# A change to a kernel

A Trainium2 kernel in raw Bass. Each change is traced through the code before it is run; then its result is given, and at the end why.

## The inputs

From the reference program:

~~~python
kernel_name = 'mk_conv_seq_d2_conv_nchw256_258f44'
~~~

The reference program's inputs, by name, type and shape:

~~~text
x: float32 [4, 256, 64, 64]
L0_conv_theta_w: float32 [128, 256]
L0_conv_theta_b: float32 [128]
L0_conv_phi_w: float32 [128, 256]
L0_conv_phi_b: float32 [128]
L0_conv_g_w: float32 [128, 256]
L0_conv_g_b: float32 [128]
L0_conv_w_w: float32 [256, 128]
L0_conv_w_b: float32 [256]
L0_conv_gamma: float32 [256]
L0_conv_beta: float32 [256]
L1_conv_theta_w: float32 [32, 256]
L1_conv_theta_b: float32 [32]
L1_conv_phi_w: float32 [32, 256]
L1_conv_phi_b: float32 [32]
L1_conv_g_w: float32 [128, 256]
L1_conv_g_b: float32 [128]
L1_conv_out_w: float32 [256, 128]
L1_conv_out_b: float32 [256]
L1_conv_gamma: float32 [1]
~~~

## The kernel

This version passes the check below. Parts that the changes do not touch are left out, as marked.

~~~python
from contextlib import ExitStack
import concourse.bass as bass
from concourse import mybir
F32 = mybir.dt.float32
F32R = mybir.dt.float32r
ALU = mybir.AluOpType
ACT = mybir.ActivationFunctionType
AX = mybir.AxisListType
P = 128
B, C, HW = 4, 256, 4096
W_IMG = 64
KT = C // P
CH = 512
NC = HW // CH
NP = B * NC
TL = CH // P
J = HW // 4
JC = J // P
D = C // 8
DV = C // 2
W1 = 2 * D + DV
PCH = CH // 4
NS = NP * TL
LEAD = 11
AHEAD = 2 * TL
LAG = 2
# ... lines 27 to 44 stand in the diff
STAGES = 7
def nonlocal_then_attention(nc, xT_in, x, wpgT, wt, wtT, wwT, ww, ew, woT, bgB, cols, eye, out):
    with ExitStack() as ctx:
        def sb(name, shape, dt=F32):
# ... lines 49 to 66 stand in the diff
        gpool = sb("gpool", [P, GPRING, PCH])
        graw = sb("graw", [P, PCH])
        gT = sb("gT", [P, 2, 2, JC, DV], F32R)
        tp = sb("tp", [2 * D, CH])
# ... lines 71 to 75 left out
        oh = sb("oh", [P, CH], F32R)
        ol = sb("ol", [P, CH], F32R)
        ostage = sb("ostage", [P, KT, CH])
# ... lines 79 to 85 stand in the diff
        nmax = sb("nmax", [P, 2, TL])
        den = sb("den", [P, 2, TL])
        lnden = sb("lnden", [P, TL])
        shift = sb("shift", [P, TL])
        shift_r = sb("shift_r", [P, TL], F32R)
# ... lines 91 to 97 stand in the diff
        scr_w = nc.dram_tensor("scr_w", [2, P, W_SET], F32)
        xin = [sem(f"xin{i}") for i in range(XRING)]
        consts = sem("consts")
        tr_hi = sem("tr_hi")
        tr_lo = sem("tr_lo")
# ... lines 103 to 106 left out
        gram_mm = sem("gram_mm")
# ... lines 108 to 117 left out
        bias_mm = sem("bias_mm")
        bias_ev = sem("bias_ev")
        w_mm = sem("w_mm")
        w_sum = sem("w_sum")
# ... lines 122 to 133 stand in the diff
        phi_pool = sem("phi_pool")
        phi_hi = sem("phi_hi")
# ... lines 136 to 139 left out
        g_mm = sem("g_mm")
        g_raw = sem("g_raw")
        g_bias = sem("g_bias")
        gt_mm = sem("gt_mm")
        gt_hi = sem("gt_hi")
        gt_lo = sem("gt_lo")
        wo_done = sem("wo_done")
# ... lines 147 to 156 left out
        sh_mm = sem("sh_mm")
        sh_ev = sem("sh_ev")
# ... lines 159 to 167 left out
        y_mm = sem("y_mm")
        y_ev = sem("y_ev")
        stored = sem("stored")
        x_v = x.rearrange("b (k p) n -> b p k n", p=P)
        xT_v = xT_in.rearrange("b (c p t) k -> b c p t k", c=NC, p=P)
        out_v = out.rearrange("b (k p) n -> b p k n", p=P)
# ... lines 174 to 180 stand in the diff
        wt_s, wwT_s, wo_s, bgB_s = cst(O_WT, 256), cst(O_WWT, 256), cst(O_WO, 256), cst(O_BGB, P)
        e_s, t1_s, vt_s, evt_s, mrep_s = (kk(mid(o, n)) for o, n in ((O_E, 512), (O_T1, 256), (O_VT, 256), (O_EVT, 256), (O_MREP, 256)))
        gb_s, mn_s, f_s, tsum_s = mid(O_GB, P), mid(O_MN, P), mid(O_F, P), mid(O_TSUM, C)
# ... lines 184 to 189 left out
        def s1_s(b):
            return mid(O_S1 + 512 * (b % 2), 512)
        def hl_s(b):
# ... lines 193 to 207 stand in the diff
            for n in range(NP):
                b, c = divmod(n, NC)
                if n >= XRING:
                    m = n - XRING
                    sp.wait_ge(tr_lo, m + 1)
                    if c in POOL_CHUNKS:
                        sp.wait_ge(acc_done, NC * (m // NC) + c + 1)
# ... lines 215 to 220 stand in the diff
                    sp.wait_ge(xs_lo, p - 1)
                sp.dma_start(xstage[:, p % 2], x_v[b, :, :, c * CH:(c + 1) * CH]).then_inc(xst[p % 2], 16)
            def save_tp(p):
                b, c = divmod(p, NC)
                sp.wait_ge(th_lo, p + 1)
                sp.dma_start(scr_theta[p, 0:D], tph[0:D].bitcast(F32)).then_inc(tp_saved, 16)
                sp.dma_start(scr_theta[p, D:2 * D], tpl[0:D].bitcast(F32)).then_inc(tp_saved, 16)
                sp.wait_ge(phi_lo, p + 1)
                sp.dma_start(scr_phi[b, 0, :, c * PCH:(c + 1) * PCH], phh[D:2 * D].bitcast(F32)).then_inc(tp_saved, 16)
                sp.dma_start(scr_phi[b, 1, :, c * PCH:(c + 1) * PCH], phl[D:2 * D].bitcast(F32)).then_inc(tp_saved, 16)
            def load_theta(m):
                if m >= TH4:
                    sp.wait_ge(e2_mm, TL * (m - TH4 + 1))
                sp.wait_ge(tp_saved, 64 * (m + 1))
                sp.dma_start(theta4[0:2 * D, m % TH4].bitcast(F32), scr_theta[m]).then_inc(th4[m % TH4], 16)
                sp.dma_start(theta4[2 * D:3 * D, m % TH4].bitcast(F32), scr_theta[m, 0:D]).then_inc(th4[m % TH4], 16)
            def load_phi(b):
                sp.wait_ge(tp_saved, 64 * NC * (b + 1))
                if b >= 2:
                    sp.wait_ge(e2_mm, TL * NC * (b - 1))
                for q in range(3):
                    sp.dma_start(phi4[D * q:D * (q + 1), b % 2].bitcast(F32), scr_phi[b, q // 2]).then_inc(ph4, 16)
            def row_shift(m):
                sp.wait_ge(sh_ev, m + 1)
                sp.dma_start(scr_shift[m], shiftT[:]).then_inc(sh_saved, 16)
                sp.wait_ge(sh_saved, 16 * (m + 1))
                sp.dma_start(theta4[3 * D:3 * D + 2, m % TH4].bitcast(F32),
                             scr_shift[m].rearrange("(h r) n -> h (r n)", h=2)).then_inc(sh_row[m % TH4], 16)
            load_x(0)
            load_x(1)
            for p in range(LEAD):
                load_x(p + 2)
                save_tp(p)
                if p == 5:
                    sp.wait_ge(w_lo, B)
                    sp.dma_start(scr_w.rearrange("a p n -> p a n"),
                                 ptf[:, 0:2 * W_SET].bitcast(F32).rearrange("p (a n) -> p a n", a=2)).then_inc(w_saved, 16)
            load_phi(0)
            for m in range(3):
                load_theta(m)
# ... lines 261 to 286 stand in the diff
            nc.gpsimd.memset(smc(S_ONE), 1.0 / HW).then_inc(ones_set, 1)
            pool.wait_ge(ones_set, 1)
            nc.gpsimd.memset(phi4[3 * D:3 * D + 2].bitcast(F32), 1.0).then_inc(one_rows, 1)
            pool.wait_ge(one_rows, 1)
            for n in range(NP):
                b, c = divmod(n, NC)
                if c == 1:
                    pool.wait_ge(xin[(n - 1) % XRING], 16 * ((n - 1) // XRING + 1))
                    pool.wait_ge(xin[n % XRING], 16 * (n // XRING + 1))
                    if b >= 2:
                        pool.wait_ge(tsum, b - 1)
                    nc.gpsimd.tensor_tensor(acc(b), xt_in[:, (n - 1) % XRING], xt_in[:, n % XRING], ALU.add).then_inc(acc_done, 2)
                elif c in POOL_CHUNKS and c > 1:
                    pool.wait_ge(xin[n % XRING], 16 * (n // XRING + 1))
                    pool.wait_ge(acc_done, NC * b + (2 if c == 3 else c if c != 6 else 5))
# ... lines 302 to 313 stand in the diff
                nc.gpsimd.tensor_scalar(tph[0:D], tp[0:D], 1.0, 1.0, ALU.mult, ALU.mult).then_inc(th_hi, 1)
            def theta_lo(p):
                pool.wait_ge(th_hi, p + 1)
                nc.gpsimd.tensor_tensor(tpl[0:D], tp[0:D], tph[0:D], ALU.subtract).then_inc(th_lo, 1)
            def bias_g(p):
                pool.wait_ge(g_raw, p + 1)
                if p >= GPRING:
                    pool.wait_ge(gt_mm, p - GPRING + 1)
                b = p // NC
                nc.gpsimd.tensor_scalar(gpool[:, p % GPRING], graw[:], smc(S_BG + b), 0.0, ALU.add, ALU.add).then_inc(g_bias, 1)
            def probs_hi(s):
                pool.wait_ge(ex2, s + 1)
                if s >= 2:
                    pool.wait_ge(pv_mm, s - 1)
# ... lines 328 to 361 stand in the diff
                    act.wait_ge(mid_ev, STAGES * (b - 2) + 1)
                for m in range(KT):
                    ins = nc.scalar.activation(kk(hl_s(b))[:, m], psum[:, 4 + 2 * (b % 2) + m, 256:512], ACT.Copy, scale=1.0 / HW)
# ... lines 365 to 398 stand in the diff
                if p >= 1:
                    act.wait_ge(th_lo, p)
# ... lines 401 to 412 stand in the diff
                if r == 0 and m >= 2:
                    act.wait_ge(ln_done, m - 1)
                nc.scalar.activation(psum[:, B_E1:B_E1 + 2], psum[:, B_E1:B_E1 + 2], ACT.Exp, bias=nmax[:, m % 2, r:r + 1],
                                     accum_out=den[:, m % 2, r:r + 1]).then_inc(ex1, 1)
                if r == TL - 1:
                    act.wait_ge(ex1, e + 1)
                    if m >= 1:
                        act.wait_ge(sh_all, m)
                    nc.scalar.activation(lnden[:], den[:, m % 2], ACT.Ln).then_inc(ln_done, 1)
            def exponent2(s):
# ... lines 423 to 425 left out
                nc.scalar.activation(expT[:, s % 2], psum[:, B_E2:B_E2 + 2], ACT.Exp).then_inc(ex2, 1)
            def attn_hi(t):
                act.wait_ge(pv_mm, TL * (t + 1))
                if t >= 1:
                    act.wait_ge(y_mm, KT * t)
                nc.scalar.copy(oh[:], psum[:, B_O]).then_inc(o_hi, 1)
            act.wait_ge(variance, 1)
            nc.scalar.activation(smc(S_RT, 2), smc(S_VAR, 2), ACT.Sqrt).then_inc(root, 1)
            nc.scalar.add_instruction(mybir.InstLoadActFuncSet(name=nc.get_next_instruction_name(), act_func_set_id=EXP_LN_SET))
            split_hi(0)
# ... lines 436 to 467 stand in the diff
                nc.tensor.matmul(o, wh, vh, start=start, stop=False)
                nc.tensor.matmul(o, wl, vh, start=False, stop=False)
                return nc.tensor.matmul(o, wh, vl, start=False, stop=stop)
            def gram(n):
                b, c = divmod(n, NC)
                pe.wait_ge(tr_lo, n + 1)
                if c == 0 and b >= 2:
# ... lines 475 to 482 stand in the diff
                o, o2 = psum[:, 2 * (i % 2)], psum[:, 2 * (i % 2) + 1]
                if i == 0:
                    pe.wait_ge(consts, 16 * N_CONST)
# ... lines 486 to 536 left out
            for m in range(KT):
                nc.tensor.transpose(psum[:, B_E1, m * P:(m + 1) * P], sw_s[:, m], ident[:])
# ... lines 539 to 550 stand in the diff
                else:
                    pe.wait_ge(w_sum, b)
# ... lines 553 to 614 stand in the diff
                if r == 0:
                    pe.wait_ge(th4[m % TH4], 32 * (m // TH4 + 1))
                    if m % NC == 0:
                        pe.wait_ge(ph4, 48 * (b + 1))
                if e >= 1:
                    pe.wait_ge(ex1, e)
                else:
                    pe.wait_ge(w_sum, B)
                for h in range(2):
                    ins = nc.tensor.matmul(psum[:, B_E1 + h], theta4[0:3 * D, m % TH4, r * P:(r + 1) * P],
                                           phi4[0:3 * D, b % 2, h * CH:(h + 1) * CH], start=True, stop=True)
                ins.then_inc(e1_mm, 1)
            def energies2(s):
# ... lines 628 to 631 left out
                if s >= 1:
# ... lines 633 to 638 stand in the diff
                ins.then_inc(e2_mm, 1)
            def attend(s):
# ... lines 641 to 643 left out
                if q == 0:
                    if t >= 1:
                        pe.wait_ge(o_lo, t)
                    if t % NC == 0:
                        pe.wait_ge(gt_lo, NC * (b + 1))
                for jj in range(2):
                    ins = split_product(psum[:, B_O], gT[:, b % 2, 0, 2 * q + jj], gT[:, b % 2, 1, 2 * q + jj],
# ... lines 651 to 703 stand in the diff
            steps = [0]
# ... lines 705 to 713 left out
            def pixel_sum(b):
# ... lines 715 to 718 left out
                nc.vector.tensor_reduce(tsum_s, acc(b).rearrange("p t c -> p c t"), AX.X, ALU.add).then_inc(tsum, 1)
            def image_result(b, stage):
# ... lines 721 to 726 stand in the diff
                        ts(mrep_s[:, k], ident[:], 0.0, smc(S_M + 2 * b + k), ALU.mult, ALU.add)
                    ins = tt(mid(O_E, 512), o2, s1_s(b), ALU.add)
# ... lines 729 to 744 left out
                else:
                    for m in range(KT):
                        ins = nc.vector.tensor_tensor_reduce(out=ef[:, O_JUNK + m * P:O_JUNK + (m + 1) * P], in0=o[:, m * P:(m + 1) * P],
# ... lines 748 to 758 stand in the diff
                    gram_sum(b - 1)
# ... lines 760 to 762 left out
                if c == DVE_CHUNKS[1]:
                    m = n - DVE_CHUNKS[1] + DVE_CHUNKS[0]
                    tt(dacc_s, xt_in[:, m % XRING], xt_in[:, n % XRING], ALU.add).then_inc(dacc, 1)
# ... lines 766 to 813 left out
            cp(su_s, psum[:, B_E1, 0:EW]).then_inc(su_ev, 1)
            def weight_sum(b):
                dve.wait_ge(w_mm, b + 1)
                tt(t32(b).rearrange("p (k n) -> p k n", k=KT), psum[:, B_E1:B_E1 + 2, 0:EW], ew_s, ALU.add).then_inc(w_sum, 1)
            def weight_lo(b):
                dve.wait_ge(w_hi, b + 1)
                ta, tb = kk(wmid(b, W_TA, KT * P)), kk(wmid(b, W_TB, KT * P))
# ... lines 821 to 829 stand in the diff
            then(ts(mid(O_GWO, C), wo_s, vc[:, V_G:V_G + 1], None, ALU.mult))
            then(cp(woh[:], mid(O_GWO, C)))
# ... lines 832 to 838 stand in the diff
                    dve.wait_ge(tp_saved, 64 * p)
                nc.vector.tensor_reduce(phip[D:2 * D].rearrange("p (r c) -> p r c", c=W_IMG // 2),
# ... lines 841 to 843 left out
                cp(phh[D:2 * D], phip[D:2 * D]).then_inc(phi_hi, 1)
                dve.wait_ge(phi_hi, p + 1)
                tt(phl[D:2 * D], phip[D:2 * D], phh[D:2 * D], ALU.subtract).then_inc(phi_lo, 1)
            def pool_g(p):
                dve.wait_ge(g_mm, p + 1)
# ... lines 849 to 864 stand in the diff
                if m >= 2 and r == 0:
                    dve.wait_ge(ex1, TL * (m - 1))
                    dve.wait_ge(sh_all, m - 1)
                nc.vector.tensor_reduce(nmax[:, m % 2, r:r + 1], psum[:, B_E1:B_E1 + 2], AX.XY, ALU.max, negate=True).then_inc(mx, 1)
            def make_shift(m):
                dve.wait_ge(ln_done, m + 1)
                tt(shift[:], nmax[:, m % 2], lnden[:], ALU.subtract).then_inc(sh_all, 1)
                dve.wait_ge(sh_all, m + 1)
                cp(shift_r[:], shift[:]).then_inc(sh_hi, 1)
                dve.wait_ge(sh_hi, m + 1)
                if m >= 1:
                    dve.wait_ge(sh_mm, m)
                cp(shift2[:, 0], shift_r[:])
                tt(shift2[:, 1], shift[:], shift_r[:], ALU.subtract).then_inc(sh_two, 1)
            def shift_out(m):
# ... lines 880 to 939 stand in the diff
    from concourse.bass_utils import run_bass_kernel_spmd
# ... lines 941 to 955 left out
        "wpgT": tiles(np.concatenate([a("L0_conv_phi_w"), a("L0_conv_g_w")]).T),
        "wt": a("L0_conv_theta_w"),
        "wtT": tiles(a("L0_conv_theta_w").T),
        "wwT": np.ascontiguousarray(a("L0_conv_w_w").T),
        "ww": tiles(a("L0_conv_w_w")),
        "ew": tiles(np.concatenate([np.eye(C, dtype=f), w1T], 1)),
# ... lines 962 to 975 left out
~~~

## The check

Each version is built for the chip and then run in the instruction-level simulator with its race detector on. The run must end, and the outputs must be finite and agree with the reference within bounds. A version can fail by a data race, a semaphore race, a deadlock, NaN or inf, wrong values, a read of memory that it has not written, or a refusal by the build. The simulator fills memory that was never written with NaN and refuses most reads of bytes that still belong to an earlier tile. The race detector takes semaphore waits and drains, with what follows from them, as order. Queue order serves between TensorE's matmuls and transposes, except in the row-tile case below; on another engine it does not order a compute instruction's write after an earlier compute instruction's read, whatever the distance. It also counts as data races, when nothing orders them, two engines on one PSUM bank and 32-partition quadrant, reads included; two matmuls from different row tiles of one tiling mode into one bank and quadrant; and two Pool instructions in which different Q7 cores both read or both write the same 16 partitions, the cores being counted from each operand's start partition. A wait on an engine's compute instruction covers its earlier compute instructions. Most reads of SBUF or PSUM bytes last written under another tensor's name are refused, padding included.

## Change 1, to the kernel above

~~~diff
--- before.py
+++ after.py
@@ -27,18 +27,21 @@
 BN_EPS = 1e-5
 EXP_LN_SET = 6
 XRING = 8
-X1RING = 16
-GPRING = 5
+XTR = 4
+XSR = LEAD + 2
+GPRING = 4
 TH4 = 4
-O_ACC, O_DACC, O_TSUM, O_S1, O_HL = 8192, 10240, 11264, 11520, 12544
-O_E, O_T1, O_GB, O_MN, O_VT, O_EVT, O_F, O_MREP, O_END = \
-    13568, 14080, 14336, 14464, 14592, 14848, 15104, 15232, 15488
-O_T32, O_GWO = 8192, 10240
+O_ACC, O_DACC, O_TSUM, O_S1, O_HL = 12288, 14336, 15360, 15616, 16640
+O_E, O_T1, O_GB, O_MN, O_VT, O_EVT, O_F, O_MREP, O_CST = \
+    17664, 18176, 18432, 18560, 18688, 18944, 19200, 19328, 19584
+O_T32, O_GWO = 12288, 14336
+O_WPG, O_WT, O_WTT, O_WWT, O_WW, O_EW, O_WO, O_BGB, O_END = \
+    [O_CST + o for o in (0, 512, 768, 1024, 1280, 1536, 2432, 2688, 2816)]
 O_V, O_SU, O_SW, O_JUNK = 0, 1040, 1488, 1744
-O_WPG, O_WT, O_WTT, O_WWT, O_WW, O_EW, O_WO, O_BGB, O_CEND = 0, 512, 768, 1024, 1280, 1536, 2432, 2688, 2816
 EW = C + W1
 XG = C + DV
-W_H, W_L, W_TA, W_TB, W_SET = 0, KT * XG, 2 * KT * XG, 2 * KT * XG + KT * P, 2 * KT * XG + 2 * KT * P
+W_XH, W_XL, W_GH, W_GL, W_TA, W_TB, W_SET = 0, KT * C, 2 * KT * C, 2 * KT * C + KT * DV, 2 * KT * XG, 2 * KT * XG + KT * P, 2 * KT * XG + 2 * KT * P
+W_X = W_GH
 S_M, S_TB, S_Q, S_CW, S_WB, S_CB, S_MU, S_DEV, S_VAR, S_S, S_D, S_FB, S_BT, S_BG, S_GB, S_RT, S_AM, S_ONE, S_W = \
     0, 8, 16, 24, 40, 48, 56, 58, 66, 68, 70, 78, 86, 90, 94, 96, 98, 106, 107
 V_BT, V_WB, V_GAM, V_BETA, V_BO, V_BTP, V_BG, V_G, V_BP, V_W = 0, 1, 3, 5, 7, 9, 10, 11, 12, 13
@@ -49,18 +52,18 @@
             return ctx.enter_context(nc.sbuf_tensor(name, shape, dt))
         def sem(name):
             return ctx.enter_context(nc.semaphore(name))
-        with nc.sbuf_tensor("first", [P, X1RING * KT * CH], F32) as first:
+        with nc.sbuf_tensor("first", [P, XSR * 2 * KT * CH], F32) as first:
             pass
-        x1f = sb("x1f", [P, X1RING * KT * CH])
-        x1 = x1f[:, :].rearrange("p (s k n) -> p s k n", s=X1RING, k=KT)
-        xt_in = first[:, :].rearrange("p (s t c) -> p s t c", s=X1RING, t=TL)
+        with nc.sbuf_tensor("first_r", [P, XSR * 2 * KT * CH], F32R) as first_r:
+            pass
+        xs = sb("xs", [P, XSR, 2, KT, CH], F32R)
+        xt_in = first[:, 0:XRING * KT * CH].rearrange("p (s t c) -> p s t c", s=XRING, t=TL)
         xstage = sb("xstage", [P, 2, KT, CH])
-        xsf = sb("xsf", [P, 2 * 2 * KT * CH], F32R)
-        xs = xsf[:, :].rearrange("p (a h k n) -> p a h k n", a=2, h=2, k=KT)
-        xT = xsf[:, :].rearrange("p (a t h c) -> p a t h c", a=2, t=TL, h=2)
         ef = sb("ef", [P, 2 * 2 * CH])
         expT = ef[:, :].rearrange("p (a j n) -> p a j n", a=2, j=2)
         ptf = sb("ptf", [P, 2 * 2 * 2 * CH], F32R)
+        xT_half = [m.rearrange("p (a t h c) -> p a t h c", a=2, t=TL, h=2)
+                   for m in (ptf[:, :], first_r[:, XRING * KT * CH:XRING * KT * CH + 2 * 2 * KT * CH])]
         pT = ptf[:, :].rearrange("p (a h j n) -> p a h j n", a=2, h=2, j=2)
         theta4 = sb("theta4", [P, TH4, CH], F32R)
         phi4 = sb("phi4", [P, 2, J], F32R)
@@ -79,7 +82,6 @@
         wset = sb("wset", [P, 2, W_SET], F32R)
         woh = sb("woh", [P, C], F32R)
         wol = sb("wol", [P, C], F32R)
-        cf = sb("cf", [P, O_CEND])
         ident = sb("ident", [P, P])
         sm = sb("sm", [P, S_W])
         vc = sb("vc", [P, V_W])
@@ -91,7 +93,7 @@
         shift2 = sb("shift2", [P, 2, TL])
         shiftT = sb("shiftT", [2 * TL, P])
         psum = ctx.enter_context(nc.psum_tensor("psum", [P, 8, 512], F32))
-        B_E2, B_E1, B_O, B_X1, B_TG, B_Y = 0, 2, 4, 5, 6, 7
+        B_E2, B_E1, B_O, B_TG, B_Y = 0, 2, 4, 5, 6
         scr_theta = nc.dram_tensor("scr_theta", [NP, 2 * D, CH], F32)
         scr_phi = nc.dram_tensor("scr_phi", [B, 2, D, J], F32)
         scr_shift = nc.dram_tensor("scr_shift", [NP, 2 * TL, P], F32)
@@ -122,12 +124,12 @@
         w_hi = sem("w_hi")
         w_lo = sem("w_lo")
         w_saved = sem("w_saved")
-        w_back = sem("w_back")
+        wx_back = sem("wx_back")
+        wp_back = sem("wp_back")
         xst = [sem(f"xst{i}") for i in range(2)]
         xs_hi = sem("xs_hi")
         xs_lo = sem("xs_lo")
-        x1_mm = sem("x1_mm")
-        x1_ev = sem("x1_ev")
+        xp_mm = sem("xp_mm")
         th_mm = sem("th_mm")
         th_half = sem("th_half")
         th_sum = sem("th_sum")
@@ -174,7 +176,7 @@
         def mid(off, n):
             return first[:, off:off + n]
         def cst(off, n):
-            return cf[:, off:off + n]
+            return first[:, off:off + n]
         def kk(ap):
             return ap.rearrange("p (k n) -> p k n", k=KT)
         wpg_s, wtT_s, ww_s, ew_s = kk(cst(O_WPG, 512)), kk(cst(O_WTT, 256)), kk(cst(O_WW, 256)), kk(cst(O_EW, KT * EW))
@@ -193,15 +195,28 @@
             return mid(O_HL + 512 * (b % 2), 512)
         def t32(b):
             return mid(O_T32 + KT * EW * (b % 2), KT * EW)
+        def xT(n):
+            return xT_half[n % XTR // 2][:, n % 2]
         def smc(off, n=1, parts=P):
             return sm[0:parts, off:off + n]
         def wmid(b, off, n):
             if b < 2:
                 return wset[:, b, off:off + n]
             return ptf[:, (b - 2) * W_SET + off:(b - 2) * W_SET + off + n]
-        N_CONST = 10
+        const_loads = ((ident[:], eye), (vc[:], cols), (cst(O_WPG, 512), wpgT), (cst(O_WTT, 256), wtT), (cst(O_BGB, P), bgB),
+                       (cst(O_WT, 256), wt), (cst(O_WWT, 256), wwT), (cst(O_WW, 256), ww), (cst(O_EW, KT * EW), ew),
+                       (cst(O_WO, 256), woT))
+        N_CONST = len(const_loads)
         POOL_CHUNKS = (0, 1, 3, 4, 6, 7)
         DVE_CHUNKS = (2, 5)
+        def theta_bank(p):
+            return B_TG if p >= LEAD else B_E2 + p % 2
+        def g_bank(p):
+            return B_TG if p >= LEAD else B_Y + p % 2
+        def early(p):
+            first = NC + 1
+            each = AHEAD // (LEAD - first)
+            return range(each * (p - first), each * (p - first + 1)) if p >= first else range(0)
         block = ctx.enter_context(nc.Block())
         @block.sync
         def _(sp):
@@ -215,6 +230,8 @@
                     else:
                         sp.wait_ge(dacc, m // NC + 1)
                 sp.dma_start(xt_in[:, n % XRING], xT_v[b, c]).then_inc(xin[n % XRING], 16)
+                if n >= 2 and n - 2 < N_CONST:
+                    sp.dma_start(*const_loads[n - 2]).then_inc(consts, 16)
             def load_x(p):
                 b, c = divmod(p, NC)
                 if p >= 2:
@@ -261,26 +278,28 @@
             row_shift(0)
             for t in range(NP + 2):
                 p = t + LEAD
+                if t >= 2:
+                    b, c = divmod(t - 2, NC)
+                    sp.wait_ge(y_ev, KT * (t - 1))
+                    sp.dma_start(out_v[b, :, :, c * CH:(c + 1) * CH], ostage[:]).then_inc(stored, 16)
                 if p + 2 < NP:
                     load_x(p + 2)
                 if t + 3 < NP:
                     if (t + 3) % NC == 0:
                         load_phi((t + 3) // NC)
                     load_theta(t + 3)
+                for b in (2, 3):
+                    if t == (0 if b == 2 else NC * (b - 1) - LEAD + 1):
+                        sp.wait_ge(w_saved, 16)
+                        sp.wait_ge(g_mm, NC * (b - 1))
+                        sp.dma_start(wset[:, b % 2, W_X:W_SET].bitcast(F32), scr_w[b - 2, :, W_X:W_SET]).then_inc(wp_back, 16)
+                    if t == NC * (b - 1) + 1:
+                        sp.wait_ge(xp_mm, KT * NC * (b - 1))
+                        sp.dma_start(wset[:, b % 2, 0:W_X].bitcast(F32), scr_w[b - 2, :, 0:W_X]).then_inc(wx_back, 16)
                 if t + 1 < NP:
                     row_shift(t + 1)
                 if p < NP:
                     save_tp(p)
-                for b in (2, 3):
-                    if t == (0 if b == 2 else NC * (b - 1) - LEAD + 1):
-                        sp.wait_ge(w_saved, 16)
-                        sp.wait_ge(g_mm, NC * (b - 1))
-                        sp.wait_ge(x1_mm, KT * NC * (b - 1))
-                        sp.dma_start(wset[:, b % 2].bitcast(F32), scr_w[b - 2]).then_inc(w_back, 16)
-                if 1 <= t <= NP:
-                    b, c = divmod(t - 1, NC)
-                    sp.wait_ge(y_ev, KT * t)
-                    sp.dma_start(out_v[b, :, :, c * CH:(c + 1) * CH], ostage[:]).then_inc(stored, 16)
             sp.wait_ge(stored, 16 * NP)
         @block.gpsimd
         def _(pool):
@@ -302,12 +321,13 @@
                     nc.gpsimd.tensor_tensor(acc(b), acc(b), xt_in[:, n % XRING], ALU.add).then_inc(acc_done, 2 if c - 1 in DVE_CHUNKS else 1)
             def split_hi(p):
                 pool.wait_ge(xst[p % 2], 16 * (p // 2 + 1))
-                pool.wait_ge(g_mm, p - 1)
-                pool.wait_ge(x1_mm, KT * (p - 1))
-                nc.gpsimd.tensor_scalar(xs[:, p % 2, 0], xstage[:, p % 2], 1.0, 1.0, ALU.mult, ALU.mult).then_inc(xs_hi, 1)
+                if p >= XSR:
+                    pool.wait_ge(xp_mm, KT * (p - XSR + 1))
+                nc.gpsimd.tensor_scalar(xs[:, p % XSR, 0], xstage[:, p % 2], 1.0, 1.0, ALU.mult, ALU.mult).then_inc(xs_hi, 1)
             def split_lo(p):
                 pool.wait_ge(xs_hi, p + 1)
-                nc.gpsimd.tensor_tensor(xs[:, p % 2, 1], xstage[:, p % 2], xs[:, p % 2, 0], ALU.subtract).then_inc(xs_lo, 1)
+                pool.wait_ge(xs_lo, p)
+                nc.gpsimd.tensor_tensor(xs[:, p % XSR, 1], xstage[:, p % 2], xs[:, p % XSR, 0], ALU.subtract).then_inc(xs_lo, 1)
             def theta_hi(p):
                 pool.wait_ge(th_sum, p + 1)
                 pool.wait_ge(tp_saved, 64 * p)
@@ -328,34 +348,26 @@
                 if s == 0:
                     pool.wait_ge(w_saved, 16)
                 nc.gpsimd.tensor_scalar(pT[:, s % 2, 0], expT[:, s % 2], 1.0, 1.0, ALU.mult, ALU.mult).then_inc(pt_hi, 1)
-            split_lo(0)
             for p in range(LEAD):
-                if p + 1 < LEAD:
-                    split_lo(p + 1)
-                else:
-                    split_hi(p + 1)
-                    split_lo(p + 1)
                 theta_lo(p)
                 bias_g(p)
+            split_hi(LEAD)
+            split_lo(LEAD)
             for s in range(NS):
                 t, q = divmod(s, TL)
                 p = t + LEAD
                 probs_hi(s)
-                if q == 0 and p + 1 < NP:
+                if q == 0 and 1 <= t and p - 1 < NP:
+                    bias_g(p - 1)
+                if q == 2 and p + 1 < NP:
                     split_hi(p + 1)
-                if q == 1 and p + 1 < NP:
-                    split_lo(p + 1)
-                if q == 2 and p < NP:
+                if q == 3 and p < NP:
                     theta_hi(p)
                     theta_lo(p)
-                if q == 3 and p < NP:
-                    bias_g(p)
+                if q == 3 and p + 1 < NP:
+                    split_lo(p + 1)
         @block.scalar
         def _(act):
-            for dst, src in ((ident[:], eye), (cst(O_WPG, 512), wpgT), (cst(O_WT, 256), wt), (cst(O_WTT, 256), wtT),
-                             (cst(O_WWT, 256), wwT), (cst(O_WW, 256), ww), (cst(O_EW, KT * EW), ew), (cst(O_WO, 256), woT),
-                             (cst(O_BGB, P), bgB), (vc[:], cols)):
-                act.dma_start(dst, src).then_inc(consts, 16)
             def gram_out(b):
                 act.wait_ge(gram_mm, NC * (b + 1))
                 if b >= 2:
@@ -365,34 +377,32 @@
                 ins.then_inc(gram_hl, 1)
             for n in range(NP):
                 act.wait_ge(xin[n % XRING], 16 * (n // XRING + 1))
-                if n >= 2:
-                    act.wait_ge(gram_mm, n - 1)
-                nc.scalar.copy(xT[:, n % 2, :, 0], xt_in[:, n % XRING]).then_inc(tr_hi, 1)
+                if n >= XTR:
+                    act.wait_ge(gram_mm, n - XTR + 1)
+                nc.scalar.copy(xT(n)[:, :, 0], xt_in[:, n % XRING]).then_inc(tr_hi, 1)
                 if n % NC == 0 and n > 0:
                     gram_out(n // NC - 1)
             gram_out(B - 1)
             def split_hi(p):
                 act.wait_ge(xst[p % 2], 16 * (p // 2 + 1))
-                if p >= 2:
-                    act.wait_ge(g_mm, p - 1)
-                    act.wait_ge(x1_mm, KT * (p - 1))
-                else:
+                if p < 2:
                     act.wait_ge(gram_mm, NP)
-                nc.scalar.copy(xs[:, p % 2, 0], xstage[:, p % 2]).then_inc(xs_hi, 1)
+                if p == 6:
+                    act.wait_ge(w_lo, B)
+                    act.wait_ge(wo_done, 1)
+                nc.scalar.copy(xs[:, p % XSR, 0], xstage[:, p % 2]).then_inc(xs_hi, 1)
             def theta_hi(p):
                 act.wait_ge(th_sum, p + 1)
                 if p >= 1:
                     act.wait_ge(tp_saved, 64 * p)
                 nc.scalar.copy(tph[0:D], tp[0:D]).then_inc(th_hi, 1)
-            def x1_out(p, m):
-                b = p // NC
-                act.wait_ge(x1_mm, KT * p + m + 1)
-                if p >= X1RING:
-                    act.wait_ge(y_ev, KT * (p - X1RING) + KT)
-                if p == 8 and m == 0:
-                    act.wait_ge(w_lo, B)
-                nc.scalar.activation(x1[:, p % X1RING, m], psum[:, B_X1], ACT.Identity,
-                                     bias=smc(S_FB + 2 * b + m)).then_inc(x1_ev, 1)
+            def y_out(t, m):
+                b = t // NC
+                act.wait_ge(y_mm, KT * t + m + 1)
+                if m == 0 and t >= 1:
+                    act.wait_ge(stored, 16 * t)
+                nc.scalar.activation(ostage[:, m], psum[:, B_Y + m], ACT.Identity,
+                                     bias=smc(S_FB + 2 * b + m)).then_inc(y_ev, 1)
             def theta_out(p):
                 b = p // NC
                 act.wait_ge(th_mm, p + 1)
@@ -401,12 +411,13 @@
                     act.wait_ge(phi_pool, p)
                 else:
                     act.wait_ge(bias_ev, 1)
-                nc.scalar.activation(tp[:], psum[0:2 * D, B_TG], ACT.Identity,
+                nc.scalar.activation(tp[:], psum[0:2 * D, theta_bank(p)], ACT.Identity,
                                      bias=smc(S_BT + b, 1, 2 * D)).then_inc(th_half, 1)
             def weight_hi(b):
                 act.wait_ge(w_sum, b + 1)
                 nc.scalar.copy(kk(wmid(b, W_TA, KT * P))[:, :, 0:2 * D], kk(t32(b))[:, :, XG:EW])
-                nc.scalar.copy(kk(wmid(b, W_H, KT * XG)), kk(t32(b))[:, :, 0:XG]).then_inc(w_hi, 1)
+                nc.scalar.copy(kk(wmid(b, W_GH, KT * DV)), kk(t32(b))[:, :, C:XG])
+                nc.scalar.copy(kk(wmid(b, W_XH, KT * C)), kk(t32(b))[:, :, 0:C]).then_inc(w_hi, 1)
             def exponent1(e):
                 m, r = divmod(e, TL)
                 act.wait_ge(mx, e + 1)
@@ -436,32 +447,29 @@
             weight_hi(0)
             split_hi(1)
             for p in range(LEAD):
-                x1_out(p, 0)
                 if 1 <= p < B:
                     weight_hi(p)
                 theta_out(p)
                 theta_hi(p)
-                x1_out(p, 1)
                 if p + 2 < LEAD:
                     split_hi(p + 2)
-            for e in range(AHEAD - 1):
-                exponent1(e)
-            for s in range(NS + LAG + 1):
+                for e in early(p):
+                    exponent1(e)
+            for s in range(NS + LAG + 4):
                 t, q = divmod(s, TL)
                 p = t + LEAD
                 if s < NS:
                     exponent2(s)
-                if s + AHEAD - 1 < NS:
-                    exponent1(s + AHEAD - 1)
-                if q == 1 and t >= 1:
+                if q == 1 and 1 <= t <= NP:
                     attn_hi(t - 1)
-                if p < NP:
-                    if q == 0:
-                        x1_out(p, 0)
-                    if q == 1:
-                        theta_out(p)
-                    if q == 3:
-                        x1_out(p, 1)
+                if s + AHEAD < NS:
+                    exponent1(s + AHEAD)
+                if q == 2 and p < NP:
+                    theta_out(p)
+                if q == 3 and 1 <= t <= NP:
+                    y_out(t - 1, 0)
+                if q == 0 and 2 <= t <= NP + 1:
+                    y_out(t - 2, 1)
         @block.tensor
         def _(pe):
             def split_product(o, wh, wl, vh, vl, start, stop):
@@ -475,8 +483,8 @@
                     pe.wait_ge(gram_ev, b - 1)
                 for t in range(TL):
                     for m in range(KT):
-                        ins = nc.tensor.matmul(psum[:, 4 + 2 * (b % 2) + m], xT[:, n % 2, t, 0, m * P:(m + 1) * P],
-                                               xT[:, n % 2, t], start=(c == 0 and t == 0), stop=(c == NC - 1 and t == TL - 1))
+                        ins = nc.tensor.matmul(psum[:, 4 + 2 * (b % 2) + m], xT(n)[:, t, 0, m * P:(m + 1) * P],
+                                               xT(n)[:, t], start=(c == 0 and t == 0), stop=(c == NC - 1 and t == TL - 1))
                 ins.then_inc(gram_mm, 1)
             def image_product(b, stage):
                 i = STAGES * b + stage
@@ -539,12 +547,13 @@
             for m in range(KT):
                 ins = nc.tensor.matmul(psum[:, B_E1, C:EW], sw_s[:, m], ew_s[:, m, C:EW], start=(m == 0), stop=(m == KT - 1))
             ins.then_inc(su_mm, 1)
-            for b in range(B):
+            def bias_product():
+                d_v = smc(S_D, 2 * B).rearrange("p (b m) -> p b m", m=2)
                 for m in range(KT):
-                    nc.tensor.matmul(psum[0:2 * D, B_Y, b:b + 1], ew_s[:, m, XG:EW], smc(S_D + 2 * b + m), start=(m == 0), stop=(m == KT - 1))
+                    nc.tensor.matmul(psum[0:2 * D, B_Y, 0:B], ew_s[:, m, XG:EW], d_v[:, :, m], start=(m == 0), stop=(m == KT - 1))
                 for m in range(KT):
-                    ins = nc.tensor.matmul(psum[:, B_Y, B + b:B + b + 1], ew_s[:, m, C:XG], smc(S_D + 2 * b + m), start=(m == 0), stop=(m == KT - 1))
-            ins.then_inc(bias_mm, 1)
+                    ins = nc.tensor.matmul(psum[:, B_Y, B:2 * B], ew_s[:, m, C:XG], d_v[:, :, m], start=(m == 0), stop=(m == KT - 1))
+                ins.then_inc(bias_mm, 1)
             def weight_product(b):
                 if b == 0:
                     pe.wait_ge(su_ev, 1)
@@ -553,62 +562,53 @@
                 for m in range(KT):
                     ins = nc.tensor.matmul(psum[:, B_E1 + m, 0:EW], v_s(b)[:, m * P:(m + 1) * P], su_s, start=True, stop=True)
                 ins.then_inc(w_mm, 1)
-            def weights(b, part, k, lo, hi):
-                return wset[:, b % 2, part + k * XG + lo:part + k * XG + hi]
-            def ready(p):
+            def project_theta(p, shifts=0):
+                b = p // NC
                 pe.wait_ge(xs_lo, p + 1)
                 if p % NC == 0:
-                    b = p // NC
                     if b < 2:
                         pe.wait_ge(w_lo, b + 1)
                     else:
-                        pe.wait_ge(w_back, 16 * (b - 1))
-            def project_x1(p, m):
-                b = p // NC
-                if m == 0:
-                    ready(p)
-                if KT * p + m >= 1:
-                    pe.wait_ge(x1_ev, KT * p + m)
+                        pe.wait_ge(wp_back, 16 * (b - 1))
+                if p >= LEAD:
+                    pe.wait_ge(sh_ev, shifts)
+                elif p >= 2:
+                    pe.wait_ge(th_sum, p - 1)
+                o, w, x = psum[:, theta_bank(p)], wset[:, b % 2], xs[:, p % XSR]
                 for k in range(KT):
-                    ins = split_product(psum[:, B_X1], weights(b, W_H, k, m * P, (m + 1) * P), weights(b, W_L, k, m * P, (m + 1) * P),
-                                        xs[:, p % 2, 0, k], xs[:, p % 2, 1, k], k == 0, k == KT - 1)
-                ins.then_inc(x1_mm, 1)
-            def project_theta(p):
-                b = p // NC
-                if p >= 1:
-                    pe.wait_ge(g_raw, p)
-                for k in range(KT):
-                    nc.tensor.matmul(psum[:, B_TG], wset[:, b % 2, W_TA + k * P:W_TA + (k + 1) * P],
-                                     xs[:, p % 2, 0, k], start=(k == 0), stop=False)
-                    ins = nc.tensor.matmul(psum[:, B_TG], wset[:, b % 2, W_TB + k * P:W_TB + (k + 1) * P], xs[:, p % 2, 1, k],
-                                           start=False, stop=(k == KT - 1))
+                    nc.tensor.matmul(o, w[:, W_TA + k * P:W_TA + (k + 1) * P], x[:, 0, k], start=(k == 0), stop=False)
+                    ins = nc.tensor.matmul(o, w[:, W_TB + k * P:W_TB + (k + 1) * P], x[:, 1, k], start=False, stop=(k == KT - 1))
                 ins.then_inc(th_mm, 1)
             def project_g(p):
                 b = p // NC
-                pe.wait_ge(th_sum, p + 1)
+                if p >= LEAD:
+                    pe.wait_ge(th_sum, p + 1)
+                elif p >= 2:
+                    pe.wait_ge(g_raw, p - 1)
+                elif p == 0:
+                    pe.wait_ge(bias_ev, 1)
+                o, w, x = psum[:, g_bank(p)], wset[:, b % 2], xs[:, p % XSR]
                 for k in range(KT):
-                    ins = split_product(psum[:, B_TG], weights(b, W_H, k, C, XG), weights(b, W_L, k, C, XG),
-                                        xs[:, p % 2, 0, k], xs[:, p % 2, 1, k], k == 0, k == KT - 1)
+                    ins = split_product(o, w[:, W_GH + k * DV:W_GH + (k + 1) * DV], w[:, W_GL + k * DV:W_GL + (k + 1) * DV],
+                                        x[:, 0, k], x[:, 1, k], k == 0, k == KT - 1)
                 ins.then_inc(g_mm, 1)
-            def turn_g(p, outs, shifts):
+            def turn_g(p, gs, shifts):
                 pe.wait_ge(g_bias, p + 1)
                 if p >= 1:
                     pe.wait_ge(gt_lo, p)
-                else:
-                    pe.wait_ge(bias_ev, 1)
-                if outs > 0:
-                    pe.wait_ge(y_ev, outs)
+                if gs > 0:
+                    pe.wait_ge(g_raw, gs)
                 if shifts > 0:
                     pe.wait_ge(sh_ev, shifts)
-                nc.tensor.transpose(psum[:, B_Y, 0:P], gpool[:, p % GPRING], ident[:]).then_inc(gt_mm, 1)
-            def turned(t):
-                return min(t + NC, NP)
-            def turn_shift(m, outs, gs):
+                nc.tensor.transpose(psum[:, B_TG, 0:P], gpool[:, p % GPRING], ident[:]).then_inc(gt_mm, 1)
+            def turn_shift(m, turned, gs):
                 pe.wait_ge(sh_two, m + 1)
-                pe.wait_ge(gt_lo, gs)
-                if outs > 0:
-                    pe.wait_ge(y_ev, outs)
-                nc.tensor.transpose(psum[0:2 * TL, B_Y, 0:P], shift2[:].rearrange("p h r -> p (h r)"), ident[:]).then_inc(sh_mm, 1)
+                pe.wait_ge(gt_lo, turned)
+                if gs > 0:
+                    pe.wait_ge(g_raw, gs)
+                if m >= 1:
+                    pe.wait_ge(sh_ev, m)
+                nc.tensor.transpose(psum[0:2 * TL, B_TG, 0:P], shift2[:].rearrange("p h r -> p (h r)"), ident[:]).then_inc(sh_mm, 1)
             def energies1(e):
                 m, r = divmod(e, TL)
                 b = m // NC
@@ -633,6 +633,7 @@
                     pe.wait_ge(ex2, s)
                 else:
                     pe.wait_ge(one_rows, 1)
+                    pe.wait_ge(th_sum, LEAD)
                 for jj in range(2):
                     ins = nc.tensor.matmul(psum[:, B_E2 + jj], phi4[0:3 * D + 2, b % 2, (2 * q + jj) * P:(2 * q + jj + 1) * P],
                                            theta4[0:3 * D + 2, t % TH4], start=True, stop=True)
@@ -651,53 +652,63 @@
                                         pT[:, s % 2, 0, jj], pT[:, s % 2, 1, jj],
                                         q == 0 and jj == 0, q == TL - 1 and jj == 1)
                 ins.then_inc(pv_mm, 1)
+            def x1_part(t, m):
+                b = t // NC
+                if t % NC == 0 and m == 0:
+                    if b < 2:
+                        pe.wait_ge(w_lo, b + 1)
+                    else:
+                        pe.wait_ge(wx_back, 16 * (b - 1))
+                if t >= 1:
+                    pe.wait_ge(y_ev, KT * (t - 1) + m + 1)
+                elif m == 0:
+                    pe.wait_ge(g_raw, LEAD)
+                w, x = wset[:, b % 2], xs[:, t % XSR]
+                for k in range(KT):
+                    cols = slice(k * C + m * P, k * C + (m + 1) * P)
+                    ins = split_product(psum[:, B_Y + m], w[:, W_XH:W_XL][:, cols], w[:, W_XL:W_GH][:, cols],
+                                        x[:, 0, k], x[:, 1, k], k == 0, False)
+                ins.then_inc(xp_mm, 1)
             def convolve(t, m):
                 pe.wait_ge(o_lo, t + 1)
-                if KT * t + m >= 1:
-                    pe.wait_ge(y_ev, KT * t + m)
-                pe.wait_ge(gt_lo, turned(t + 1))
-                pe.wait_ge(sh_ev, min(t + 3, NP))
                 if t == 0 and m == 0:
                     pe.wait_ge(wo_done, 1)
-                split_product(psum[:, B_Y], woh[:, m * P:(m + 1) * P], wol[:, m * P:(m + 1) * P], oh[:], ol[:],
-                              True, True).then_inc(y_mm, 1)
+                split_product(psum[:, B_Y + m], woh[:, m * P:(m + 1) * P], wol[:, m * P:(m + 1) * P], oh[:], ol[:],
+                              False, True).then_inc(y_mm, 1)
             weight_product(0)
+            bias_product()
             for p in range(LEAD):
-                project_x1(p, 0)
+                project_theta(p)
                 if 1 <= p < B:
                     weight_product(p)
-                project_theta(p)
-                project_x1(p, 1)
                 project_g(p)
                 if 1 <= p <= NC:
                     turn_g(p - 1, 0, 0)
-            for e in range(AHEAD):
-                energies1(e)
-                if e == TL + 1:
-                    turn_shift(0, 0, NC)
+                for e in early(p):
+                    energies1(e)
+                if p == LEAD - 1:
+                    turn_shift(0, NC, 0)
             for s in range(NS + LAG + 3):
                 t, q = divmod(s, TL)
                 p = t + LEAD
                 if s < NS:
                     energies2(s)
+                if q == 0 and t + NC < NP:
+                    turn_g(t + NC, min(p, NP), t + 1)
+                if q == 1 and t + 1 < NP:
+                    turn_shift(t + 1, min(t + NC + 1, NP), min(p, NP))
+                if q in (0, 1) and 1 <= t <= NP:
+                    x1_part(t - 1, q)
                 if LAG <= s < NS + LAG:
                     attend(s - LAG)
-                if q == 0 and p < NP:
-                    project_x1(p, 0)
-                if q == 1 and t + 1 < NP:
-                    turn_shift(t + 1, KT * max(t - 1, 0), turned(t))
-                if q == 1 and p < NP:
-                    project_theta(p)
+                if q == 2 and p < NP:
+                    project_theta(p, t + 2)
+                if s + AHEAD < NS:
+                    energies1(s + AHEAD)
                 if q in (2, 3) and 1 <= t <= NP:
                     convolve(t - 1, q - 2)
-                if s + AHEAD < NS:
-                    energies1(s + AHEAD)
-                if q == 2 and p < NP:
+                if q == 3 and p < NP:
                     project_g(p)
-                if q == 3 and p < NP:
-                    project_x1(p, 1)
-                if q == 3 and t + NC < NP:
-                    turn_g(t + NC, KT * t, min(t + 2, NP))
         @block.vector
         def _(dve):
             tt, ts, stt, cp = nc.vector.tensor_tensor, nc.vector.tensor_scalar, nc.vector.scalar_tensor_tensor, nc.vector.tensor_copy
@@ -721,6 +732,8 @@
                 i = STAGES * b + stage
                 o, o2 = psum[:, 2 * (i % 2)], psum[:, 2 * (i % 2) + 1]
                 dve.wait_ge(mid_mm, i + 1)
+                if i == 0:
+                    dve.wait_ge(consts, 16 * N_CONST)
                 if stage == 0:
                     then(cp(smc(S_M + 2 * b, 2), o[:, 0:2]))
                     for k in range(KT):
@@ -748,11 +761,10 @@
                                                              in1=ww_s[:, m], scale=1.0, scalar=0.0, op0=ALU.mult, op1=ALU.add,
                                                              accum_out=smc(S_Q + 2 * b + m))
                 ins.then_inc(mid_ev, 1)
-            dve.wait_ge(consts, 16 * N_CONST)
             for n in range(NP):
                 b, c = divmod(n, NC)
                 dve.wait_ge(tr_hi, n + 1)
-                tt(xT[:, n % 2, :, 1], xt_in[:, n % XRING], xT[:, n % 2, :, 0], ALU.subtract).then_inc(tr_lo, 1)
+                tt(xT(n)[:, :, 1], xt_in[:, n % XRING], xT(n)[:, :, 0], ALU.subtract).then_inc(tr_lo, 1)
                 if b >= 1 and c == 0:
                     if b >= 2:
                         image_result(b - 2, STAGES - 1)
@@ -821,9 +833,14 @@
                 ts(tb[:, :, 0:2 * D], kk(ident[:]), 0.0, None, ALU.mult)
                 cp(tb[:, :, 2 * D:4 * D], kk(t32(b))[:, :, XG:EW])
                 tt(ta[:, :, 2 * D:4 * D], kk(t32(b))[:, :, XG:EW], ta[:, :, 0:2 * D], ALU.subtract)
-                tt(kk(wmid(b, W_L, KT * XG)), kk(t32(b))[:, :, 0:XG], kk(wmid(b, W_H, KT * XG)), ALU.subtract).then_inc(w_lo, 1)
+                tt(kk(wmid(b, W_GL, KT * DV)), kk(t32(b))[:, :, C:XG], kk(wmid(b, W_GH, KT * DV)), ALU.subtract)
+                tt(kk(wmid(b, W_XL, KT * C)), kk(t32(b))[:, :, 0:C], kk(wmid(b, W_XH, KT * C)), ALU.subtract).then_inc(w_lo, 1)
+            def split_x(p):
+                dve.wait_ge(xs_hi, p + 1)
+                tt(xs[:, p % XSR, 1], xstage[:, p % 2], xs[:, p % XSR, 0], ALU.subtract).then_inc(xs_lo, 1)
             weight_sum(0)
             weight_lo(0)
+            split_x(0)
             dve.wait_ge(bias_mm, 1)
             ts(smc(S_BT, B, 2 * D), psum[0:2 * D, B_Y, 0:B], vc[0:2 * D, V_BTP:V_BTP + 1], None, ALU.add)
             ts(smc(S_BG, B), psum[:, B_Y, B:2 * B], vc[:, V_BG:V_BG + 1], None, ALU.add).then_inc(bias_ev, 1)
@@ -832,7 +849,7 @@
             tt(wol[:], mid(O_GWO, C), woh[:], ALU.subtract).then_inc(wo_done, 1)
             def theta_sum(p):
                 dve.wait_ge(th_half, p + 1)
-                tt(tp[:], psum[2 * D:4 * D, B_TG], tp[:], ALU.add).then_inc(th_sum, 1)
+                tt(tp[:], psum[2 * D:4 * D, theta_bank(p)], tp[:], ALU.add).then_inc(th_sum, 1)
             def phi_out(p):
                 dve.wait_ge(th_sum, p + 1)
                 if p >= 1:
@@ -849,16 +866,16 @@
                 if p >= 1:
                     dve.wait_ge(g_bias, p)
                 nc.vector.tensor_reduce(graw[:].rearrange("p (r c) -> p r c", c=W_IMG // 2),
-                                        psum[:, B_TG].rearrange("p (r i c j) -> p r c i j", i=2, j=2, c=W_IMG // 2),
+                                        psum[:, g_bank(p)].rearrange("p (r i c j) -> p r c i j", i=2, j=2, c=W_IMG // 2),
                                         AX.XY, ALU.max).then_inc(g_raw, 1)
             def split_g(p):
                 b, c = divmod(p, NC)
                 dve.wait_ge(gt_mm, p + 1)
                 if b >= 2:
                     dve.wait_ge(pv_mm, TL * NC * (b - 1))
-                cp(gT[:, b % 2, 0, c], psum[:, B_Y, 0:P]).then_inc(gt_hi, 1)
+                cp(gT[:, b % 2, 0, c], psum[:, B_TG, 0:P]).then_inc(gt_hi, 1)
                 dve.wait_ge(gt_hi, p + 1)
-                tt(gT[:, b % 2, 1, c], psum[:, B_Y, 0:P], gT[:, b % 2, 0, c], ALU.subtract).then_inc(gt_lo, 1)
+                tt(gT[:, b % 2, 1, c], psum[:, B_TG, 0:P], gT[:, b % 2, 0, c], ALU.subtract).then_inc(gt_lo, 1)
             def row_max(e):
                 m, r = divmod(e, TL)
                 dve.wait_ge(e1_mm, e + 1)
@@ -880,60 +897,50 @@
                 dve.wait_ge(sh_mm, m + 1)
                 if m >= 1:
                     dve.wait_ge(sh_saved, 16 * m)
-                cp(shiftT[:], psum[0:2 * TL, B_Y, 0:P]).then_inc(sh_ev, 1)
+                cp(shiftT[:], psum[0:2 * TL, B_TG, 0:P]).then_inc(sh_ev, 1)
             def probs_lo(s):
                 dve.wait_ge(pt_hi, s + 1)
                 tt(pT[:, s % 2, 1], expT[:, s % 2], pT[:, s % 2, 0], ALU.subtract).then_inc(pt_lo, 1)
             def attn_lo(t):
                 dve.wait_ge(o_hi, t + 1)
                 tt(ol[:], psum[:, B_O], oh[:], ALU.subtract).then_inc(o_lo, 1)
-            def add_x1(t, m):
-                dve.wait_ge(y_mm, KT * t + m + 1)
-                dve.wait_ge(x1_ev, KT * t + m + 1)
-                if m == 0 and t >= 1:
-                    dve.wait_ge(stored, 16 * t)
-                tt(ostage[:, m], psum[:, B_Y], x1[:, t % X1RING, m], ALU.add).then_inc(y_ev, 1)
             for p in range(LEAD):
                 if 1 <= p < B:
                     weight_sum(p)
                 theta_sum(p)
+                if p + 1 < LEAD:
+                    split_x(p + 1)
                 phi_out(p)
                 if 1 <= p < B:
                     weight_lo(p)
                 pool_g(p)
                 if 1 <= p <= NC:
                     split_g(p - 1)
-            for e in range(AHEAD):
-                row_max(e)
-                if e == TL + 1:
+                for e in early(p):
+                    row_max(e)
+                if p == LEAD - 1:
                     make_shift(0)
-                if e == TL + 2:
                     shift_out(0)
             for s in range(NS + LAG + 2):
                 t, q = divmod(s, TL)
                 p = t + LEAD
+                if q == 0 and t + 1 < NP:
+                    make_shift(t + 1)
+                if q == 0 and t + NC < NP:
+                    split_g(t + NC)
                 if 1 <= s <= NS:
                     probs_lo(s - 1)
-                if q == 0 and t >= 1 and t - 1 + NC < NP:
-                    split_g(t - 1 + NC)
                 if q == 1 and t + 1 < NP:
                     shift_out(t + 1)
-                if q == 1 and 1 <= t:
+                if q == 2 and 1 <= t <= NP:
                     attn_lo(t - 1)
-                if q == 2 and p < NP:
-                    theta_sum(p)
-                if q == 2 and 1 <= t:
-                    add_x1(t - 1, 0)
-                if q == 3 and p < NP:
-                    pool_g(p)
                 if s + AHEAD < NS:
                     row_max(s + AHEAD)
                 if q == 2 and p < NP:
+                    theta_sum(p)
+                if q == 3 and p < NP:
                     phi_out(p)
-                if q == 3 and 1 <= t:
-                    add_x1(t - 1, 1)
-                if q == 0 and t + 1 < NP:
-                    make_shift(t + 1)
+                    pool_g(p)
 def kernel(**inputs):
     import numpy as np
     import concourse.bacc as bacc
~~~

### Trace

1. Hunks in order.
 - Constants: X1RING goes; XTR = 4 and XSR = 13 come; GPRING goes from 5 to 4. Offsets move to 12288 and up, the constants to 19584 to 22400. The weight set is split into W_XH, W_XL, W_GH, W_GL, W_TA, W_TB.
 - Tensors: x1f, xsf and cf go. `first` (F32), `first_r` (F32R) and `xs` share one region; `xT_half` lies in ptf and first_r.
 - PSUM: B_X1 goes, B_TG = 5, B_Y = 6 and 7.
 - Semaphores: wx_back, wp_back and xp_mm replace w_back, x1_mm and x1_ev.
 - Helpers: theta_bank, g_bank, `early`.
 - SP: the constant loads move here, the store moves to t >= 2, and the weight reload is split in two.
 - Pool: split_lo for p < LEAD leaves, and bias_g moves later.
 - ACT: x1_out becomes y_out; exponent1 enters the lead loop through `early(p)`.
 - PE: x1_part accumulates into B_Y with convolve; energies1 enters the lead loop through `early(p)`.
 - DVE: split_x is added, add_x1 is removed, row_max enters the lead loop, and the constants wait moves.

2. Space. xs takes 13·2·2·512·4 = 106,496 bytes per partition; x1f, xsf and cf gave back 65,536 + 16,384 + 11,264 = 93,184, and gpool gives back 512. The growth is 12,800 bytes. The tensors in sight: xs 106,496, xstage 8,192, ef 8,192, ptf 16,384, theta4 8,192, phi4 8,192, gpool 2,048, graw 512, gT 16,384, tp 2,048, oh and ol 4,096, ostage 4,096, wset 2·2048·4 = 16,384, woh and wol 2,048, ident 512, and about 1,140 of small ones. That is 204,916. Lines 71 to 75 (tph, tpl, phip, phh, phl) are left out; from the slices used they need about 5,632. The total is near 210,548 against about 208 KiB. It appears to fit, with the unseen lines as the remainder.

3. Aliasing. Does xs overwrite live bytes of `first`? Slot p covers words 2048p to 2048p + 2047. Slots 0 to 3 lie on xt_in and slots 4 and 5 on the first_r half of xT (8192 to 12288). ACT writes slot 0 only after `act.wait_ge(variance, 1)` and `act.wait_ge(gram_mm, NP)`. Slot 6 begins at 12288, where t32 lies; slot 7 covers O_GWO; slots 9 and 10 cover the constants, ew_s among them. `if p == 6:` waits `w_lo` at B and `wo_done`, after the last weight_sum and the last read of GWO. The xs bytes are written under xs before PE reads them. This closes.

4. xs_lo increments. DVE makes 1 to 11 and Pool the rest. Pool's `pool.wait_ge(xs_lo, p)` orders the handover. For xs_hi, Pool's split_hi(11) follows bias_g(10), which follows g_raw 11, g_mm 11, xs_lo 11 and xs_hi 11. Both handovers are ordered.

5. Early PSUM banks. project_theta(p) uses bank p % 2 and waits th_sum at p - 1, the release of p - 2. project_g(0) uses bank 6 after bias_ev, since bias_product writes there; project_g(1) uses bank 7. Both theta readers finish before energies2(0), by `pe.wait_ge(th_sum, LEAD)`. No collision shows.

6. The constants. SP issues them at n = 2 to 11, ten transfers. PE waits `16 * N_CONST` at i == 0, and DVE now does so in image_result at i == 0. These precede the printed uses.

7. Energies in the lead loop. `early`: first = 9, AHEAD = 8, each = 8 // 2 = 4. So early(9) = 0..3 and early(10) = 4..7, and p < 9 gives nothing.
 At p = 9 PE issues project_theta(9), project_g(9), and then energies1(0) to energies1(3). energies1(0) has m = 0 and r = 0, so it meets `pe.wait_ge(th4[m % TH4], 32 * (m // TH4 + 1))`, th4[0] >= 32, and `pe.wait_ge(ph4, 48 * (b + 1))`, ph4 >= 48.
 Question: can SP issue those loads while PE stands there?

8. The SP order. The lead block reads `for p in range(LEAD):` with `load_x(p + 2)` and `save_tp(p)`; after the loop, at the outer indentation, come `load_phi(0)` and `for m in range(3): load_theta(m)`. Counting from line 221, where the print resumes, line 251 is the `for p` and lines 258 to 260 are the loads; the next hunk begins at 261 with `row_shift(0)`. The diff leaves these lines alone. So SP must pass save_tp(10) before either load is issued.
 ph4's data condition, `tp_saved` at 64·8 = 512, is met by chunks 0 to 7. Position on the queue still holds the load behind save_tp(8), save_tp(9) and save_tp(10).

9. What save_tp(10) needs. `sp.wait_ge(th_lo, p + 1)` with p = 10 asks th_lo >= 11. That is Pool's theta_lo(10), which waits th_hi 11. ACT's theta_hi(10) waits th_sum 11; DVE's theta_sum(10) waits th_half 11; ACT's theta_out(10) waits th_mm 11. th_mm is incremented once per project_theta, so the eleventh increment is project_theta(10). On PE that call belongs to iteration p = 10, after energies1(0) to energies1(3) of iteration 9.

10. The cycle. PE at energies1(0) waits th4[0], whose only increments are in load_theta. load_theta(0) stands behind save_tp(10) on SP. save_tp(10) needs project_theta(10), which stands behind energies1(0) on PE. Could PE run project_theta(10) ahead of the waiting matmul? The Trainium skill's TensorE page states that matmuls stay in program order and that only LDWEIGHTS are pulled ahead, so no.
 A second chain meets the same point: ACT at p = 9 issues exponent1(0), which waits mx 1 from DVE's row_max(0), which waits e1_mm 1, so ACT and DVE also stop before theta_out(10) and theta_sum(10).
 In the earlier order energies1 ran only after all of LEAD, when project_theta(10) was already issued, so the same SP order was enough there.

11. Remaining places. x1_part opens the B_Y group with start at k == 0, and convolve ends it with start False. xs slot 0 is reused at p = 13 after xp_mm >= 2, which x1_part(0, 0) and x1_part(0, 1) provide at t = 1, q = 0 and 1. All of this is in the steady loop, which PE never enters.

12. Weighing. The space sum is close but fits on the visible lines, and aliasing, semaphores and early banks close. The wait cycle of steps 7 to 10 exists on every schedule and is met in lead iteration 9, before the steady loop. The forecast is a deadlock: PE waits for theta and phi loads that SP can issue only after PE's own next projection.

Verdict before the run: it deadlocks (chance of passing: 3 in 100).

### Result

The version deadlocked.

~~~text
DeadlockException: Deadlock detected!
simulate(): machine quiescent with 20 timeline(s) still parked — deadlock:
  core 0 I-1759: parked on SemWait { wait: SyncWait { sync_type: semaphore, id: 163, ant_name: Some("mx"), wait_mode: sem_ge_imm, wait_value: Some(1), wait_reg: None }, receive_overhead_ns: 8 }
  core 0 I-229: parked on SemWait { wait: SyncWait { sync_type: semaphore, id: 147, ant_name: Some("th_lo"), wait_mode: sem_ge_imm, wait_value: Some(11), wait_reg: None }, receive_overhead_ns: 0 }
  core 0 I-3490: parked on SemWait { wait: SyncWait { sync_type: semaphore, id: 156, ant_name: Some("th4_0"), wait_mode: sem_ge_imm, wait_value: Some(32), wait_reg: None }, receive_overhead_ns: 12 }
  core 0 I-6995: parked on SemWait { wait: SyncWait { sync_type: semaphore, id: 162, ant_name: Some("e1_mm"), wait_mode: sem_ge_imm, wait_value: Some(1), wait_reg: None }, receive_overhead_ns: 7 }
[cut]
~~~

## Trying a fix

Steps 7 to 10 found it: th4_0 at 32 is PE's wait, th_lo at 11 SP's, mx and e1_mm at 1 ACT's and DVE's. The loads must follow save_tp(8). Two later cycles are mended too: store before wx_back, split_g(16) before attend(31).

~~~diff
--- before.py
+++ after.py
@@ -273,10 +273,15 @@
                     sp.dma_start(scr_w.rearrange("a p n -> p a n"),
                                  ptf[:, 0:2 * W_SET].bitcast(F32).rearrange("p (a n) -> p a n", a=2)).then_inc(w_saved, 16)
-            load_phi(0)
-            for m in range(3):
-                load_theta(m)
+                if p == NC:
+                    load_phi(0)
+                    for m in range(3):
+                        load_theta(m)
             row_shift(0)
             for t in range(NP + 2):
                 p = t + LEAD
+                for b in (2, 3):
+                    if t == NC * (b - 1) + 1:
+                        sp.wait_ge(xp_mm, KT * NC * (b - 1))
+                        sp.dma_start(wset[:, b % 2, 0:W_X].bitcast(F32), scr_w[b - 2, :, 0:W_X]).then_inc(wx_back, 16)
                 if t >= 2:
                     b, c = divmod(t - 2, NC)
@@ -294,7 +299,4 @@
                         sp.wait_ge(g_mm, NC * (b - 1))
                         sp.dma_start(wset[:, b % 2, W_X:W_SET].bitcast(F32), scr_w[b - 2, :, W_X:W_SET]).then_inc(wp_back, 16)
-                    if t == NC * (b - 1) + 1:
-                        sp.wait_ge(xp_mm, KT * NC * (b - 1))
-                        sp.dma_start(wset[:, b % 2, 0:W_X].bitcast(F32), scr_w[b - 2, :, 0:W_X]).then_inc(wx_back, 16)
                 if t + 1 < NP:
                     row_shift(t + 1)
@@ -873,5 +875,5 @@
                 dve.wait_ge(gt_mm, p + 1)
                 if b >= 2:
-                    dve.wait_ge(pv_mm, TL * NC * (b - 1))
+                    dve.wait_ge(pv_mm, TL * (NC * (b - 1) - 1) + c // 2 + 1)
                 cp(gT[:, b % 2, 0, c], psum[:, B_TG, 0:P]).then_inc(gt_hi, 1)
                 dve.wait_ge(gt_hi, p + 1)
~~~

save_tp(8) needs only projection 8, so the loads no longer wait behind energies1(0). At t = 9 the x reload needs xp_mm 16, given at s = 33, and no longer waits for the store behind exponent1(44). Chunk 16 overwrites chunk 0, last read by attend(28), so pv_mm 29 suffices and attend(31) may follow turn_shift(9). No tensor grows. The risk is a wait on a left-out line or a further fault in the steady loop, which never ran. Chance of passing: 77 in 100.

The patched version passed the check.

The patched version passes and cures the fault; it was not run on a chip, and no hunk ran alone. "must follow save_tp(8)" is false: save_tp(7) suffices. "Two later cycles" is false: x1_part(8, 0) waits `w_lo`; wx_back 16 is first awaited at x1_part(16, 0). Moving that reload was needless and drops the order that y_ev 32 gave its second transfer after that wait. The place to mend is there: put it back.

## Why change 1 failed

The deciding rule, that PE keeps its program order, comes with the TensorE page of the Trainium skill: matmuls start and complete in order. Before the change, energies1 followed the whole lead loop, so the loads after it came in time.

The second fault follows the same rule on two queues. split_g(16) asked for all of image 0's attends, attend(31) included, while turn_shift(9) stood ahead of attend(31) and waited gt_lo 17. The slot of chunk c is last read by attend(28 + c // 2), so for c = 0 the count 29 is enough.

A chip would hang too: the skill's hang page names unsatisfiable semaphore waits as a cause.

The trace in hindsight. The forecast was right, and steps 7 to 10 decided it.

Step 12 is false where it says "aliasing, semaphores and early banks close". A second cycle stands in the steady loop at t = 8, where `split_g(t + NC)` is split_g(16) and waits pv_mm 4·8·1 = 32. The first deadlock hides it, and no run met it by itself. The patched version lacks it: split_g(16) stays at t = 8 but waits pv_mm 29, and attend(28) at s = 30 comes before turn_shift(9) at s = 33.

Step 2 rested partly on left-out lines; the simulation started, so the space doubt is settled.

To carry over. When compute calls move earlier into a lead loop, check for each wait they carry that the DMA raising it is issued on its own queue ahead of any wait that needs work behind that call. After one cycle is found, trace moved waits in the later loop at ring and image boundaries too.
